# A change to a kernel

A Trainium2 kernel in raw Bass. Each change is traced through the code before it is run; then its result is given, and at the end why.

## The inputs

From the reference program:

~~~python
kernel_name = 'mk_prb_d1_jaxref_r8_047af4'
~~~

The reference program's inputs, by name, type and shape:

~~~text
L0_attn_x: float32 [2, 1024, 128]
L0_attn_qkv_w: float32 [384, 128]
L0_attn_qkv_b: float32 [384]
L0_attn_out_w: float32 [128, 128]
L0_attn_out_b: float32 [128]
L0_ffn_ew: float32 [6, 3]
L0_ffn_act_w: float32 [6]
L0_ffn_We: float32 [20, 128, 128]
L0_ffn_be: float32 [20, 128]
L0_ffn_Wq: float32 [6, 128, 128]
L0_ffn_Wk: float32 [6, 128, 128]
L0_ffn_Wv: float32 [6, 128, 128]
L0_ffn_Wo: float32 [6, 128, 128]
L0_ffn_ln_g: float32 [128]
L0_ffn_ln_b: float32 [128]
~~~

## The kernel

This version passes the check below. Parts that the changes do not touch are left out, as marked.

~~~python
import concourse.bass as bass
from concourse import mybir
from contextlib import ExitStack
F32 = mybir.dt.float32
BF16 = mybir.dt.bfloat16
ACT = mybir.ActivationFunctionType
ALU = mybir.AluOpType
AX = mybir.AxisListType
D = 128
NB, S = 2, 1024
T = NB * S
TT = T // 128
TB = S // 128
CH = 512
NCH = S // CH
HA, DA = 16, 8
HB, DB = 8, 16
NODES, PREV = 6, 5
UP = 8
RING = 4
STAGES = 4
KROW = 96
MROW = KROW
KALL = KROW + 3
STRIP = 32
GQ = 256
VW = 32
LROW = 16
SCALE_A, SCALE_B = DA ** -0.5, DB ** -0.5
# ... lines 30 to 33 left out
def edges():
    first, out = 0, []
    for c in range(NODES):
# ... lines 37 to 40 left out
KEY_TILES = {"A": [[0], [1, 7], [2, 6], [3, 5], [4]], "B": [[j] for j in range(TB)]}
N_TILES = {kind: len(KEY_TILES[kind]) for kind in "AB"}
N_PROBS = {"A": 5, "B": 4}
MT_SLOT = {"A": 1, "B": 3}
def key_tiles(kind, i):
    out, at = [], 0
    for j in KEY_TILES[kind][i]:
        q0 = 128 * j if kind == "A" else 0
        out.append((j, at, q0))
        at += S - q0
    return out
def query_tiles(kind, i):
    if kind == "B":
        return [(i, 0, S)]
    return [(TB - 1 - j, at, at + S - q0) for j, at, q0 in key_tiles(kind, i)]
def width(kind, i):
    return query_tiles(kind, i)[-1][2]
def pieces(kind, i):
    return [(lo, min(lo + CH, width(kind, i))) for lo in range(0, width(kind, i), CH)]
# ... lines 60 to 72 stand in the diff
            (4, 4): ("va", 2), (5, 2): ("va", 3)}
KINDS = ["A0", "AL", "AZ", "B0", "BL", "BE", "T"]
TIMES = {"A0": 1, "AL": NB * HA // UP - 2, "AZ": 1, "B0": 1, "BL": (NODES - 1) * NB, "BE": 1, "T": 1}
EXTRA = {"A0": START_AT, "AL": {}, "AZ": PREP_A_AT, "B0": PREP_AT, "BL": {**NODE_AT, **PREP_AT},
# ... lines 77 to 86 stand in the diff
    if which is None:
        return None
    turns = [0, 2, 3, 5, 6] if which == "A" and kind[0] != "A" else list(range(N_TILES[which]))
    return turns.index(turn) if turn in turns else None
def which_turns(kind):
    return "A" if kind[0] == "A" else "B"
def kind_at(kind, k, lag):
    if k - lag >= 0:
        return None if kind == "T" else kind[0]
    return {"A0": None, "AL": "A", "AZ": "A", "B0": "A", "BL": "B", "BE": "B", "T": "B"}[kind]
class Count:
    def __init__(self, **per):
        self.per = {k: per.get(k, 0) for k in KINDS}
    def before(self, kind, r):
        n = sum(self.per[x] * TIMES[x] for x in KINDS[:KINDS.index(kind)])
        return n + r * self.per[kind] if TIMES[kind] > 1 and self.per[kind] else n
    def after(self, kind, r):
        return self.before(kind, r) + self.per[kind]
# ... lines 105 to 108 left out
PHASES = Count(A0=1, AL=1, AZ=1, B0=1, BL=1, BE=1)
# ... lines 110 to 112 left out
PREPS = Count(AZ=1, B0=1, BL=1)
PREP_STEPS = Count(**{k: len(EXTRA[k]) for k in ("AZ", "B0", "BL")})
NODE_PHASES = Count(BL=1)
NORMS = Count(B0=NB, BL=1, BE=1, T=1)
CUR_COPIES = Count(BL=4)
# ... lines 118 to 120 left out
def added(kind, r, k):
    if k < -3:
        return ADDED.before(kind, r) - (N_TILES[kind_at(kind, 0, 3)] if kind_at(kind, 0, 3) else 0)
    return ADDED.before(kind, r) + steps_before(kind, k + 3, 2)
def piece_no(kind, k, j):
    which = kind_at(kind, k, 2)
    return pieces_before(kind, k) + sum(len(pieces(which, t)) for t in range(j))
def prep_no(kind, what, w):
    return [v for _, v in sorted(EXTRA[kind].items())].index((what, w)) + 1
def dual_attention_kernel(nc, x, w_qk, w_va, w_oa, b_a, out_b, cos, sin, ew, act_w, we_t, we_q,
                          be, wq, wk, wv, wo, ln_g, ln_b, out):
    ctx = ExitStack()
    with ctx:
# ... lines 134 to 139 left out
        qk_dram = {"A": nc.dram_tensor("dram_qk_a", (2, 6, NB * HA * DA, S), BF16).ap(),
                   "B": nc.dram_tensor("dram_qk_b", (2, 6, NB * HB * DB, S), BF16).ap()}
        raw_dram = {"A": nc.dram_tensor("dram_raw_a", (NB * HA, 128, GQ), F32).ap(),
                    "B": nc.dram_tensor("dram_raw_b", (NB * HB, 128, GQ), F32).ap()}
        rec_dram = {"A": nc.dram_tensor("dram_rec_a", (NB, HA, S), F32).ap(),
                    "B": nc.dram_tensor("dram_rec_b", (NB, HB, S), F32).ap()}
        srcT = sb("srcT", [128, NODES * T])
# ... lines 147 to 150 left out
        probs = [sb(f"probs{s}", [128, S]) for s in range(N_PROBS["B"])]
        vtok_a = sb("vtok_a", [128, TT * D])
        vtok_b = sb("vtok_b", [128, NB * TB * D])
        comp = sb("comp", [128, NODES * 5 * D])
        cur = sb("cur", [128, 4 * D])
# ... lines 156 to 159 left out
        ctx_a = sb("ctx_a", [128, T])
        table = sb("table", [128, 2 * S])
        ctx_b = sb("ctx_b", [128, S])
        rec_b = sb("rec_b", [128, S])
        vsrc = sb("vsrc", [128, S])
        full = [sb(f"full{s}", [128, CH]) for s in range(STAGES)]
        parts = [sb(f"parts{s}", [128, 3, CH], BF16) for s in range(STAGES)]
# ... lines 167 to 171 left out
        rope = [sb(f"rope{s}", [128, CH]) for s in range(2)]
# ... lines 173 to 176 left out
        ones_row = sb("ones_row", [1, 128])
        ewb = sb("ewb", [128, NODES * 3])
        actb = sb("actb", [128, NODES])
        be_sb = sb("be_sb", [128, NODES * 3])
        vbias = sb("vbias", [128, NODES * 3])
        row_o = sb("row_o", [1, 128])
        row_n = sb("row_n", [1, 128])
# ... lines 184 to 189 left out
        zeros = sb("zeros", [128, CH])
        fin = sb("fin", [128, T])
        raw_w = srcT[:, 2 * T:5 * T]
        we_t_sb = raw_w[:, 0:NODES * 3 * D]
        we_q_sb = raw_w[:, NODES * 3 * D:NODES * 4 * D]
        w4_sb = raw_w[:, NODES * 4 * D:NODES * 8 * D]
        xn = fin
        exps = {"B": probs, "A": probs + [rec_b]}
        s1 = [pb(f"s1_{n}", [128, S]) for n in range(2)]
        s2 = [pb(f"s2_{n}", [128, CH]) for n in range(2)]
        cps = pb("cps", [128, CH])
        misc = pb("misc", [128, CH])
        sems = ("wqk_in wa_in wb_in dve_const pool_const ln_stats ln_pow xn_ready xt_ps xt_sb dve_order rot_ps rot_done "
                "rope_full rope_hi rope_res rope_mid a_low va_ps va_sb comp_ps comp_sb wo_ready bias_ps bias_used x_ready "
                "cur_ready s1_ready max_done max_parts "
                "mt_ready mrow_sb s2_ready exp_done pv_done ctx_sb vs_ready prep_ps prep_full parts_done v_ready "
                "node_ready vsrc_in sums_in ctx_in rec_ready rec_out rec_in ctx_ready last_ctx xa_ps xa_done fin_ps fin_sb "
                "fin_stats fin_pow out_ready stored")
        (wqk_in, wa_in, wb_in, dve_const, pool_const, ln_stats, ln_pow, xn_ready, xt_ps, xt_sb, dve_order, rot_ps, rot_done,
         rope_full, rope_hi, rope_res, rope_mid, a_low, va_ps, va_sb, comp_ps, comp_sb, wo_ready, bias_ps,
         bias_used, x_ready, cur_ready, s1_ready, max_done,
         max_parts, mt_ready, mrow_sb, s2_ready, exp_done, pv_done, ctx_sb, vs_ready, prep_ps, prep_full,
         parts_done, v_ready, node_ready, vsrc_in, sums_in, ctx_in, rec_ready, rec_out, rec_in, ctx_ready, last_ctx, xa_ps,
         xa_done, fin_ps, fin_sb, fin_stats, fin_pow, out_ready, stored) = [sem(n) for n in sems.split()]
        x_in = [sem(f"x_in{n}") for n in range(NB)]
        qk_in = [sem(f"qk_in{n}") for n in range(RING)]
        ctx_out = [sem(f"ctx_out{n}") for n in range(2)]
        written = sem("written")
        a_written = [sem(f"a_written{n}") for n in range(STAGES)]
        half = [s1[n // 2][:, n % 2 * CH:(n % 2 + 1) * CH] for n in range(4)]
        misc_rows = misc[MROW:KALL, :].bitcast(BF16)
        def need(eng, s, value):
# ... lines 222 to 235 stand in the diff
        def head_row(kind, r, k, b):
            if kind[0] == "A" or kind == "B0" and k < 0:
                return {"A0": 0, "AL": r * UP + UP, "AZ": 3 * UP, "B0": 4 * UP}[kind] + k
            here = {"B0": 0, "BL": b * -1 + 1, "BE": 1, "T": 0}[kind]
            other = {"B0": 1, "BL": b, "BE": 0, "T": 1}[kind]
            return here * HB + k if 0 <= k < UP else other * HB + k % UP
        block = ctx.enter_context(nc.Block())
        @block.sync
        def _(sp):
# ... lines 245 to 261 left out
            sp.dma_start(we_q_sb.rearrange("p (n d) -> p n d", n=NODES),
                         we_q.rearrange("n p d -> p n d")).then_inc(wb_in, 16)
            for n, w in enumerate((wq, wk, wv, wo)):
                sp.dma_start(w4_sb[:, n * NODES * D:(n + 1) * NODES * D].rearrange("p (n d) -> p n d", n=NODES),
# ... lines 266 to 268 left out
            def write_parts(which, n, rows, op, w, done, parts_ready, only=(0, 1, 2)):
                for part in only:
                    lo, hi, step = (Q_ROWS, K_ROWS)[op][part]
                    groups = len(range(lo, hi, step))
                    sp.wait_ge(*parts_ready[part])
                    sp.dma_start(qk_dram[which][op, lo:hi:step, rows, w * CH:(w + 1) * CH
                                                ].rearrange("r p s -> p r s"),
                                 parts[n % STAGES][:, part:part + 1, :].broadcast_to([128, groups, CH])
                                 ).then_inc(done, 16)
            def write_a(n, only=(0, 1, 2)):
                b, w, op = n // (2 * NCH), n // 2 % NCH, n % 2
                write_parts("A", n, slice(b * 128, (b + 1) * 128), op, w, a_written[n % STAGES],
# ... lines 281 to 289 left out
            def load_unit(kind, r, k, b):
                which = "B" if kind[0] == "B" or (kind, k) == ("AZ", UP) else "A"
                row = 0 if (kind, k) == ("AZ", UP) else head_row(kind, r, k, b)
                dims, slot = (DA, DB)[which == "B"], k % RING
                if k < UP:
                    need(sp, pv_done, added(kind, r, k - RING))
                else:
                    need(sp, written, 4 * 3 * 16 * PREPS.after(kind, r))
                for op, dst in ((0, qs[slot]), (1, ks[slot])):
                    sp.dma_start(dst[0:6 * dims, :],
                                 qk_dram[which][op, :, bass.ds(row * dims, dims), :]
# ... lines 301 to 304 left out
            def store(n):
                t0, tiles = FINISH[n]
                sp.wait_ge(out_ready, n + 1)
                sp.dma_start(out.rearrange("(t p) d -> p t d", p=128)[:, t0:t0 + tiles, :],
                             fin[:, t0 * D:(t0 + tiles) * D].rearrange("p (t d) -> p t d", d=D)).then_inc(stored, 16)
            def norm_batches(kind, b):
                return {"B0": [0, 1], "BL": [b], "BE": [0], "T": [1]}.get(kind, [])
            def read_before(kind, r, b, which_of, what):
                which, heads, width = ("A", HA, DA) if kind == "B0" else ("B", HB, DB)
                cols = heads * S // 128
                for n in which_of:
                    batch = norm_batches(kind, b)[n]
                    raw = raw_dram[which][bass.ds(batch * heads, heads), :, :]
                    if what == "sums":
                        sp.dma_start(sums[:, n * cols:(n + 1) * cols],
                                     raw[:, LROW:128:VW, :].rearrange("h g (a n) -> h g a n", n=cols)
                                     ).then_inc(sums_in, 16)
                        continue
                    dst = ctx_a[:, n * S:(n + 1) * S] if which == "A" else ctx_b
                    for g in range(S // GQ):
                        sp.dma_start(dst[:, g * GQ:(g + 1) * GQ], raw[:, g * VW:g * VW + width, :]
                                     ).then_inc(ctx_in, 16)
            def spread_reciprocals(kind, r, b):
                which, heads, width = ("A", HA, DA) if kind == "B0" else ("B", HB, DB)
                cols = heads * S // 128
                sp.wait_ge(rec_ready, NORMS.after(kind, r))
# ... lines 331 to 336 stand in the diff
                    src = rec_dram[which][bass.ds(batch, 1), :, :].rearrange("o h n -> (o h) n")
                    sp.dma_start(dst, src.unsqueeze(1).broadcast_to([heads, width, S])).then_inc(rec_in, 16)
            def phase(kind, r, c, b):
                ph = PHASES.before(kind, r)
                for k in range(STEPS[kind]):
                    u = UP * ph + k
                    if k < UP - 1 and kind != "T":
                        load_unit(kind, r, k + 1, b)
                    if kind_at(kind, k, 3):
                        sp.wait_ge(ctx_sb, u - 2)
                        sp.dma_start(raw_dram[kind_at(kind, k, 3)][bass.ds(head_row(kind, r, k - 3, b), 1), :, :
                                                                   ].rearrange("o p n -> (o p) n"),
                                     csb[(k - 3) % 2][:, :]).then_inc(ctx_out[(k - 3) % 2], 16)
                    if k in READ_AT.get(kind, {}):
                        for s in ctx_out if k == 2 else ():
                            sp.wait_ge(s, 16 * (UP // 2) * ph)
                        sp.wait_ge(prep_ps, PREP_STEPS.before(kind, r))
                        if kind == "T":
                            sp.wait_ge(fin_ps, 2)
# ... lines 356 to 361 stand in the diff
                        write_a(2 * NCH + k - 3)
                    if kind == "A0" and k == UP - 1:
                        for s in a_written:
                            sp.wait_ge(s, 2 * 3 * 16)
                    if kind in PREPARES and k == 5:
                        need(sp, node_ready, 2 * NODE_PHASES.after(kind, r))
                        need(sp, prep_ps, PREP_STEPS.before(kind, r))
                        sp.dma_start(vsrc[:, :], srcT[:, bass.ds((c + 1) // 2 * T + b * S, S)]
# ... lines 370 to 382 stand in the diff
            for s in ctx_out:
                sp.wait_ge(s, 16 * UP // 2 * (NB * HA // UP + NODES * NB))
            sp.wait_ge(written, 4 * 3 * 16 * NODES * NB)
            sp.wait_ge(rec_out, 16 * NORMS.after("T", 0))
        @block.gpsimd
        def _(pool):
            pl = nc.gpsimd
# ... lines 390 to 398 left out
            for n in range(NB):
# ... lines 400 to 406 left out
            pl.memset(ones_row[:, :], 1.0).then_inc(pool_const, 1)
# ... lines 408 to 434 left out
            def phase(kind, r, c, b):
                ph = PHASES.before(kind, r)
                for k in range(STEPS[kind]):
                    u = UP * ph + k
                    if kind_at(kind, k, 1):
                        v, nm, mp = u - 1, neg_max[(k - 1) % 2], mparts[(k - 1) % 2]
                        pool.wait_ge(max_done, MAXIMA.before(kind, r) + (steps_before(kind, k, 0) if k else 0))
# ... lines 442 to 450 left out
                    if kind != "T":
                        which = kind[0]
                        dims = (DA, DB)[which == "B"]
                        batch = {"A0": 0, "AL": r, "AZ": 1, "B0": 0, "BL": b * -1 + 1, "BE": 1}[kind]
                        head = {"AL": (r * -1 + 1) * UP, "AZ": UP}.get(kind, 0) + k
                        need(pool, pv_done, added(kind, r, k - RING))
                        if kind in ("A0", "AL") and k == 0:
                            pool.wait_ge(va_sb, TT // 4 if kind == "AL" else TB // 4)
                        if which == "B":
                            pool.wait_ge(v_ready, NCH * PREPS.before(kind, r))
                        src = (vtok_a, vtok_b)[which == "B"][:, :].rearrange("p (t d) -> p t d", d=D)
                        pl.tensor_copy(vs[k % RING][:, :, 0:dims],
                                       src[:, bass.ds(batch * TB, TB), bass.ds(head * dims, dims)]
# ... lines 464 to 473 left out
                    if kind == "A0" and k == UP - 1:
                        pool.wait_ge(comp_sb, 3 * NODES)
                        pool.wait_ge(bias_used, 2)
                        pl.tensor_copy(cur[:, 0:2 * D], comp[:, 0:2 * D]).then_inc(cur_ready, 1)
                        pl.tensor_copy(cur_bias[:, 0:2], bias_b[:, 0:2]).then_inc(cur_ready, 1)
                    if kind == "BL" and k == 0:
                        pool.wait_ge(mrow_sb, u - 1)
                        pl.tensor_tensor(cur[:, 0:2 * D], comp[:, bass.ds(c * 5 * D, 2 * D)], zeros[:, 0:2 * D],
                                         ALU.add).then_inc(cur_ready, 1)
                        pl.tensor_copy(cur[:, 2 * D:4 * D], comp[:, bass.ds(c * 5 * D - 2 * D, 2 * D)]
                                       ).then_inc(cur_ready, 1)
                        pl.tensor_copy(cur_bias[:, 0:2], bias_b[:, bass.ds(c * 3, 2)]).then_inc(cur_ready, 1)
                        pl.tensor_copy(cur_bias[:, 2:3], bias_b[:, bass.ds(c * 3 - 1, 1)]).then_inc(cur_ready, 1)
                    if kind == "T" and k == 0:
                        deviations(0)
                    if k == NORM_AT.get(kind):
                        pool.wait_ge(rec_in, 16 * NORMS.after(kind, r))
                        pool.wait_ge(ctx_in, 16 * (S // GQ) * NORMS.after(kind, r))
                        if kind == "B0":
                            for n in range(NB):
                                pl.tensor_tensor(ctx_a[:, n * S:(n + 1) * S], ctx_a[:, n * S:(n + 1) * S],
                                                 table[:, n * S:(n + 1) * S], ALU.mult).then_inc(ctx_ready, 1)
                        else:
                            pl.tensor_tensor(ctx_b[:, :], ctx_b[:, :], rec_b[:, :], ALU.mult).then_inc(ctx_ready, 1)
                    for n in CUT_AT[kind].get(k, []):
                        g = 4 * PREPS.before(kind, r) + n
                        f, p = full[n % STAGES], parts[n % STAGES]
                        pool.wait_ge(prep_full, g + 1)
                        pl.tensor_tensor(p[:, 0, :], f[:, :], zeros[:, :], ALU.add).then_inc(parts_done, 1)
                        pool.wait_ge(parts_done, 4 * g + 1)
                        pl.tensor_tensor(f[:, :], f[:, :], p[:, 0, :], ALU.subtract).then_inc(parts_done, 1)
                        pool.wait_ge(parts_done, 4 * g + 2)
# ... lines 506 to 512 stand in the diff
        def _(act):
            def transposed(g):
                act.wait_ge(xt_ps, g + 1)
                nc.scalar.copy(srcT[:, g * CH:(g + 1) * CH], half[g]).then_inc(xt_sb, 1)
            def high_part(n):
                act.wait_ge(rope_full, n + 1)
                need(act, a_written[n % STAGES], 3 * 16 * (n // STAGES))
# ... lines 520 to 523 left out
            def values_a(g):
                act.wait_ge(va_ps, g + 1)
                nc.scalar.copy(vtok_a[:, g * CH:(g + 1) * CH], half[2 + g]).then_inc(va_sb, 1)
            def products(n):
                for w in range(3):
                    act.wait_ge(comp_ps, n + 1)
                    nc.scalar.activation(comp[:, (5 * n + w) * D:(5 * n + w + 1) * D],
# ... lines 531 to 545 left out
            for n in range(2, NODES):
                products(n)
            def phase(kind, r, c, b):
                ph = PHASES.before(kind, r)
                for k in range(STEPS[kind]):
                    u = UP * ph + k
                    for i in range(TURNS[kind]):
# ... lines 553 to 555 left out
                        which = kind_at(kind, k, 2)
                        j = step_at(kind, which, i)
                        if j is not None:
                            x0 = PIECES.before(kind, r) + piece_no(kind, k, j)
                            scale = (SCALE_A, SCALE_B)[which == "B"]
                            buf = exps[which][j % N_PROBS[which]]
                            need(act, pv_done, added(kind, r, k - 3) + j - N_PROBS[which] + 1)
                            for n, (lo, hi) in enumerate(pieces(which, j)):
# ... lines 564 to 567 left out
                        if i == 0 and kind_at(kind, k, 3):
                            act.wait_ge(pv_done, added(kind, r, k - 3))
                            need(act, ctx_out[(k - 3) % 2], 16 * ((UP // 2) * ph + (k - 3) // 2))
# ... lines 571 to 576 left out
                        if done in EXTRA[kind]:
                            extra(kind, r, c, b, ph, *EXTRA[kind][done])
            def extra(kind, r, c, b, ph, what, w):
                preps = PREPS.before(kind, r)
                steps = PREP_STEPS.before(kind, r) + (prep_no(kind, what, w) if kind in PREPARES else 0)
                if what == "node":
                    act.wait_ge(prep_ps, steps)
                    act.wait_ge(cur_ready, CUR_FIRST + CUR_COPIES.after(kind, r))
# ... lines 585 to 591 stand in the diff
                    bias = cur_bias[:, (what == "k"):(what == "k") + 1]
                    nc.scalar.activation(full[n % STAGES][:, :], misc[:, :], ACT.Identity, bias=bias
                                         ).then_inc(prep_full, 1)
                elif what == "v":
                    act.wait_ge(prep_ps, steps)
                    need(act, vs_ready, UP * ph)
                    nc.scalar.copy(vtok_b[:, bass.ds(b * TB * D + w * CH, CH)], misc[:, :]).then_inc(v_ready, 1)
                elif what == "va":
                    act.wait_ge(va_ps, w + 1)
                    nc.scalar.copy(vtok_a[:, w * CH:(w + 1) * CH], misc[:, :]).then_inc(va_sb, 1)
# ... lines 602 to 608 stand in the diff
        @block.vector
        def _(dve):
            ve = nc.vector
            order = [0]
            def after(ins):
                order[0] += 1
                ins.then_inc(dve_order, 1)
                dve.wait_ge(dve_order, order[0])
            def moments(src, t0, tiles):
                for t in range(t0, t0 + tiles):
                    last = ve.bn_stats(stats[:, 6 * t:6 * t + 6], src[:, t * D:(t + 1) * D])
                after(last)
                for t in range(t0, t0 + tiles):
                    last = ve.bn_aggr(mv[:, 2 * t:2 * t + 2], stats[:, 6 * t:6 * t + 6])
                after(last)
# ... lines 624 to 626 left out
            for n in range(NB):
# ... lines 628 to 636 left out
            def turn(m, bank):
# ... lines 638 to 640 left out
                need(dve, rope_full, n)
                ve.scalar_tensor_tensor(rope[h][:, :], bank[:, :], bias_a[:, 2 * op + h:2 * op + h + 1],
                                        table[:, h * S + w * CH:h * S + (w + 1) * CH], ALU.add, ALU.mult
                                        ).then_inc(rot_done, 1)
                if h:
                    dve.wait_ge(rot_done, m + 1)
                    need(dve, a_low, n - STAGES + 1)
# ... lines 648 to 650 left out
            for n in range(2 * NCH):
                for h in range(2):
                    turn(2 * n + h, (s2[0], s2[1], cps, misc)[(2 * n + h) % 4])
# ... lines 654 to 658 left out
            for n in range(NODES):
                ve.tensor_scalar(comp[:, (5 * n + 3) * D:(5 * n + 4) * D], w4_sb[:, (3 * NODES + n) * D:(3 * NODES + n + 1) * D],
                                 actb[:, n:n + 1], None, ALU.mult)
                last = ve.tensor_scalar(comp[:, (5 * n + 4) * D:(5 * n + 5) * D], we_q_sb[:, n * D:(n + 1) * D],
                                        ewb[:, 3 * n:3 * n + 1], None, ALU.mult)
            last.then_inc(wo_ready, 1)
            def biases(w):
                dve.wait_ge(bias_ps, w + 1)
                if w == 0:
                    ve.tensor_tensor(vbias[:, :], misc[:, 0:3 * NODES], ewb[:, :], ALU.mult).then_inc(bias_used, 1)
                    dve.wait_ge(bias_used, 1)
                    after(ve.tensor_copy(bias_b[:, :], vbias[:, :]))
                    after(ve.tensor_tensor(bias_b[:, 2:3 * NODES:3], be_sb[:, 0:3 * NODES:3], ewb[:, 0:3 * NODES:3],
                                           ALU.mult))
                elif w == 1:
                    ve.tensor_tensor(bias_b[:, 2:3 * NODES:3], misc[:, 0:NODES], bias_b[:, 2:3 * NODES:3],
                                     ALU.add).then_inc(bias_used, 1)
                elif w == 2:
                    ve.tensor_tensor(row_o[:, :], misc[0:1, 0:128], row_o[:, :], ALU.add)
                    ve.tensor_copy(row_n[:, :], misc[0:1, 128:256]).then_inc(bias_used, 1)
                else:
                    ve.tensor_tensor(lnb[:, :], misc[:, 0:128], lnb[:, :], ALU.add).then_inc(bias_used, 1)
            biases(0)
            def last_moments(n):
                t0, tiles = FINISH[n]
                dve.wait_ge(fin_sb, (t0 + tiles) // 4)
                moments(fin, t0, tiles)
                ve.tensor_scalar_add(rstd[:, t0:t0 + tiles], mv[:, 2 * t0 + 1:2 * (t0 + tiles):2], EPS_B
                                     ).then_inc(fin_stats, 1)
            def finish(n):
                t0, tiles = FINISH[n]
                dve.wait_ge(fin_pow, n + 1)
                for t in range(t0, t0 + tiles):
                    last = ve.tensor_scalar(fin[:, t * D:(t + 1) * D], fin[:, t * D:(t + 1) * D], mv[:, 2 * t:2 * t + 1],
                                            rstd[:, t:t + 1], ALU.subtract, ALU.mult)
                after(last)
                cols = slice(t0 * D, (t0 + tiles) * D)
                f3 = fin[:, cols].rearrange("p (t d) -> p t d", d=D)
                after(ve.tensor_tensor(f3, f3, lng[:, :].unsqueeze(1).broadcast_to([128, tiles, D]), ALU.mult))
                ve.tensor_tensor(fin[:, cols], fin[:, cols], xtok[:, cols], ALU.add).then_inc(out_ready, 1)
            def phase(kind, r, c, b):
                ph = PHASES.before(kind, r)
# ... lines 701 to 703 left out
                for k in range(STEPS[kind]):
                    u = UP * ph + k
                    for i in range(TURNS[kind]):
                        if kind != "T":
                            if i == 0:
                                need(dve, max_parts, 4 * (u - 1))
                            n = steps_before(kind, k, 0) + i
                            dve.wait_ge(s1_ready, MAXIMA.before(kind, r) + n + 1)
                            for t, lo, hi in query_tiles(kind[0], i):
# ... lines 713 to 719 stand in the diff
                                ve.reciprocal(sums[:, n * cols:(n + 1) * cols], sums[:, n * cols:(n + 1) * cols]
                                              ).then_inc(rec_ready, 1)
                        what, g = EXTRA[kind].get((k, i), ("", 0))
                        if what == "bias":
                            biases(g)
                        if what == "rot":
                            turn(g, misc)
                        if what == "xa":
                            dve.wait_ge(x_ready, 1)
# ... lines 729 to 735 stand in the diff
                cols = slice(w * CH, (w + 1) * CH)
                ve.tensor_tensor(ctx_b[:, cols], ctx_b[:, cols], rec_b[:, cols], ALU.mult).then_inc(last_ctx, 1)
            for n in range(1, len(FINISH)):
                last_moments(n)
            for n in range(1, len(FINISH)):
                finish(n)
        @block.tensor
        def _(pe):
            te = nc.tensor
            def mm(dst, lhsT, rhs, start=True, stop=True):
                return te.matmul(dst, lhsT, rhs, start=start, stop=stop)
            def mm_strips(dst, lhsT, rhs, start=True, stop=True):
                for c0 in range(0, 128, STRIP):
                    last = te.matmul(dst[c0:c0 + STRIP, :], lhsT[:, c0:c0 + STRIP], rhs, start=start, stop=stop,
                                     tile_position=(0, c0))
                return last
            pe.wait_ge(pool_const, 4)
            def transposes(batch):
                for t in range(batch * TB, (batch + 1) * TB):
                    pe.wait_ge(xn_ready, t + 1)
                    last = te.transpose(half[t // 4][:, t % 4 * 128:(t % 4 + 1) * 128], xn[:, t * D:(t + 1) * D],
                                        ident[:, :])
                    if t % 4 == 3:
                        last.then_inc(xt_ps, 1)
            def rotate(m, bank):
                chunk, w = m // 4, m % 4
                mm(bank[:, :], w_a[:, w * D:(w + 1) * D], srcT[:, chunk * CH:(chunk + 1) * CH]).then_inc(rot_ps, 1)
            def values_a(g, bank):
                for t in range(4):
                    last = mm(bank[:, t * D:(t + 1) * D], srcT[:, (4 * g + t) * D:(4 * g + t + 1) * D],
                              w_a[:, 4 * D:5 * D])
                last.then_inc(va_ps, 1)
            def products(n):
                need(pe, va_sb, min(n - 1, 2))
                need(pe, comp_sb, 3 * (n - 3))
                for w in range(3):
                    last = mm(half[n % 4][:, w * D:(w + 1) * D], we_t_sb[:, (3 * n + w) * D:(3 * n + w + 1) * D],
                              w4_sb[:, (w * NODES + n) * D:(w * NODES + n + 1) * D])
                last.then_inc(comp_ps, 1)
            transposes(0)
            pe.wait_ge(wqk_in, 16)
            for m in range(4 * NCH):
                pe.wait_ge(xt_sb, m // 4 + 1)
                need(pe, rot_done, m - 3)
                rotate(m, (s2[0], s2[1], cps, misc)[m % 4])
# ... lines 781 to 791 left out
            def biases(w):
                if w == 0:
                    for n in range(NODES):
                        for x in range(3):
                            last = mm(misc[:, 3 * n + x:3 * n + x + 1],
                                      w4_sb[:, (x * NODES + n) * D:(x * NODES + n + 1) * D],
                                      be_sb[:, 3 * n + x:3 * n + x + 1])
                elif w == 1:
                    pe.wait_ge(bias_used, 1)
                    pe.wait_ge(wo_ready, 1)
                    for n in range(NODES):
                        last = mm(misc[:, n:n + 1], comp[:, (5 * n + 3) * D:(5 * n + 4) * D],
                                  vbias[:, 3 * n + 2:3 * n + 3])
                elif w == 2:
                    mm(misc[0:1, 0:128], bias_a[:, 4:5], w_a[:, 5 * D:6 * D])
                    last = mm(misc[0:1, 128:256], bias_b[:, 3 * NODES - 1:3 * NODES], ident[:, :])
                else:
                    last = mm(misc[:, 0:128], ones_row[:, :], row_o[:, :])
                last.then_inc(bias_ps, 1)
            pe.wait_ge(rot_done, 4 * NCH)
            biases(0)
            for n in range(2, NODES):
                products(n)
            pe.wait_ge(comp_sb, 3 * NODES)
            pe.wait_ge(pool_const, N_CONST)
            def context(which, u, i, k, exp_no):
                pe.wait_ge(exp_done, exp_no)
                if i == 0:
                    need(pe, ctx_sb, u)
                    pe.wait_ge(vs_ready, u + 1)
                for j, at, q0 in key_tiles(which, i):
                    for g in range(q0 // GQ, S // GQ):
                        lo, hi = max(g * GQ, q0), (g + 1) * GQ
                        last = te.matmul(cps[g * VW:(g + 1) * VW, lo - g * GQ:GQ], vs[k % RING][:, j, :],
                                         exps[which][i % N_PROBS[which]][:, at + lo - q0:at + hi - q0],
                                         start=(i == 0), stop=(j == last_tile(which, g)),
                                         tile_position=(0, g * VW))
                last.then_inc(pv_done, 1)
            def release(kind, r, what, w):
                preps = PREPS.before(kind, r)
                if what == "mt":
                    return mrow_sb, UP * PHASES.before(kind, r) + w
# ... lines 834 to 840 stand in the diff
                    return {"bias": bias_used, "rot": rot_done, "va": va_sb}[what], w + 1
                return (xa_done, w + 1) if what == "xa" else (fin_sb, w + 1)
            def bank_free(kind, r, k, i, extra):
                uses = [(u, MT_SLOT[which_turns(kind)], 0, "mt", u) for u in range(STEPS[kind]) if kind_at(kind, u, 1)]
                uses = sorted(uses + [(*at, 1, *v) for at, v in EXTRA[kind].items()])
                n = [x[:3] for x in uses].index((k, i, int(extra)))
                if n:
                    need(pe, *release(kind, r, *uses[n - 1][3:]))
                else:
                    need(pe, mrow_sb, UP * PHASES.before(kind, r) - 1)
            def extra(kind, r, c, b, what, w):
                cols = slice(w * CH, (w + 1) * CH)
# ... lines 853 to 872 stand in the diff
                    biases(w)
                elif what == "rot":
                    pe.wait_ge(xt_sb, w // 4 + 1)
                    rotate(w, misc)
                elif what == "va":
                    values_a(w, misc)
# ... lines 879 to 885 stand in the diff
                    pe.wait_ge(ctx_ready, NORMS.after(kind, r))
                    last_node(0, w, misc, ("skip", "context"))
            def last_node(batch, w, bank, terms):
                at = (5 * (NODES - 1)) * D
                for t in range(4 * w, 4 * w + 4):
# ... lines 891 to 901 stand in the diff
            def phase(kind, r, c, b):
                ph = PHASES.before(kind, r)
                for k in range(STEPS[kind]):
                    u = UP * ph + k
                    which = kind_at(kind, k, 2)
                    for i in range(TURNS[kind]):
                        j = step_at(kind, which, i)
                        if j is not None:
# ... lines 910 to 912 left out
                            for n, (lo, hi) in enumerate(pieces(which, j)):
                                x0 = piece_no(kind, k, j) + n
                                bank = s2[x0 % 2]
                                need(pe, exp_done, PIECES.before(kind, r) + x0 - 1)
                                for t, at, q0 in key_tiles(which, j):
                                    first, end = max(lo, at), min(hi, at + S - q0)
                                    if first >= end:
                                        continue
                                    diagonal = which == "A" and first == at
                                    last = mm_strips(bank[:, first - lo:end - lo], ky[0:KALL, t * 128:(t + 1) * 128],
                                              q[0:KALL, q0 + first - at:q0 + end - at], stop=not diagonal)
                                    if diagonal:
                                        last = mm_strips(bank[:, at - lo:at - lo + 128], ident_h[:, :], mask_k[:, :],
                                                  start=False)
                                last.then_inc(s2_ready, 1)
                        if kind != "T":
# ... lines 929 to 932 left out
                            need(pe, max_done, MAXIMA.before(kind, r) + n - 1)
                            for t, at, end in query_tiles(kind[0], i):
                                for lo, hi in pieces(kind[0], i):
                                    lo, hi = max(lo, at), min(hi, end)
                                    if lo >= hi:
                                        continue
                                    diagonal = kind[0] == "A" and hi == end
                                    last = mm_strips(s1[n % 2][:, lo:hi], q[0:KROW, t * 128:(t + 1) * 128],
                                              ky[0:KROW, lo - at:hi - at], stop=not diagonal)
                                    if diagonal:
                                        last = mm_strips(s1[n % 2][:, end - 128:end], ident_h[:, :], mask_q[:, :],
                                                  start=False)
                            last.then_inc(s1_ready, 1)
                        if i == 0 and kind_at(kind, k, 3):
                            context(kind_at(kind, k, 3), u - 3, N_TILES[kind_at(kind, k, 3)] - 1, k - 3,
                                    PIECES.before(kind, r) + pieces_before(kind, k))
                        elif j:
                            context(which, u - 2, j - 1, k - 2, PIECES.before(kind, r) + piece_no(kind, k, j))
                        if i == MT_SLOT[which_turns(kind)] and kind_at(kind, k, 1):
                            pe.wait_ge(max_parts, 4 * u)
                            bank_free(kind, r, k, i, False)
                            for t in range(TB):
                                last = te.transpose(misc_rows[:, t * 128:(t + 1) * 128],
                                                    mparts[(k - 1) % 2][:, t:3 * TB:TB], ident_h[:, :],
                                                    tile_position=(0, MROW))
                            last.then_inc(mt_ready, 1)
# ... lines 959 to 965 stand in the diff
            for w in range(NCH):
                pe.wait_ge(last_ctx, w + 1)
                last_node(1, w, (misc, s2[0])[w], ("context",))
def rotation_tables():
    import numpy as np
    half = DA // 2
    inv = (1.0 / np.float32(10000.0) ** (np.arange(half, dtype=np.float32) / np.float32(half))).astype(np.float32)
    angles = np.outer(np.arange(S, dtype=np.float32), inv).astype(np.float32)
    cos, sin = np.cos(angles).T, np.sin(angles).T
    cos = np.tile(np.concatenate([cos, cos]), (HA, 1))
    sin = np.tile(np.concatenate([-sin, sin]), (HA, 1))
    return np.ascontiguousarray(cos, dtype=np.float32), np.ascontiguousarray(sin, dtype=np.float32)
def kernel(**inputs):
# ... lines 979 to 982 left out
    swap = np.arange(D).reshape(HA, 2, DA // 2)[:, ::-1].reshape(-1)
# ... lines 984 to 986 left out
    order = np.array([e for node, _ in edges() for e in node])
# ... lines 988 to 1009 left out
    return r.results[0]["out"].reshape(NB, S, D)
~~~

## The check

Each version is built for the chip and then run in the instruction-level simulator with its race detector on. The run must end, and the outputs must be finite and agree with the reference within bounds. A version can fail by a data race, a semaphore race, a deadlock, NaN or inf, wrong values, a read of memory that it has not written, or a refusal by the build. The simulator fills memory that was never written with NaN and refuses most reads of bytes that still belong to an earlier tile.

## Change 1, to the kernel above

~~~diff
--- before.py
+++ after.py
@@ -60,13 +60,13 @@
 def last_tile(kind, g):
     return [j for tiles in KEY_TILES[kind] for j in tiles if kind == "B" or 128 * j < GQ * (g + 1)][-1]
 N_PIECES = {k: sum(len(pieces(k, j)) for j in range(N_TILES[k])) for k in "AB"}
-NODE_AT = {(4, 1): ("node", 0), (4, 5): ("node", 1)}
-PREP_AT = {(4, 7): ("q", 0), (5, 1): ("q", 1), (5, 5): ("k", 0), (5, 7): ("k", 1),
+NODE_AT = {(4, 4): ("node", 0), (4, 6): ("node", 1)}
+PREP_AT = {(1, 1): ("k", 0), (1, 5): ("k", 1), (5, 1): ("q", 0), (5, 5): ("q", 1),
            (6, 1): ("v", 0), (6, 5): ("v", 1)}
-PREP_A_AT = {(2, 2): ("q", 0), (3, 2): ("q", 1), (4, 2): ("k", 0), (5, 2): ("k", 1),
+PREP_A_AT = {(2, 2): ("k", 0), (3, 2): ("k", 1), (4, 2): ("q", 0), (5, 2): ("q", 1),
              (6, 2): ("v", 0), (6, 4): ("v", 1)}
 XA_AT = {(1, 1): ("xa", 0), (1, 5): ("xa", 1), (2, 1): ("xa", 2), (2, 5): ("xa", 3)}
-FIN_AT = {(4, 1): ("fin", 0), (4, 5): ("fin", 1)}
+FIN_AT = {(4, 4): ("fin", 0), (4, 6): ("fin", 1)}
 START_AT = {(0, 0): ("bias", 1), (0, 1): ("bias", 2), (0, 2): ("bias", 3),
             (0, 4): ("rot", 8), (1, 2): ("rot", 9), (1, 4): ("rot", 10), (2, 2): ("rot", 11),
             (2, 4): ("rot", 12), (3, 2): ("rot", 13), (3, 4): ("rot", 14), (4, 2): ("rot", 15),
@@ -77,10 +77,10 @@
          "BE": {**XA_AT, **FIN_AT}, "T": {}}
 PREPARES = ("AZ", "B0", "BL")
 CUT_AT = {**{k: {} for k in ("A0", "AL", "BE", "T")}, "AZ": {3: [0], 4: [1], 5: [2], 6: [3]},
-          "B0": {5: [0, 1], 6: [2, 3]}, "BL": {5: [0, 1], 6: [2, 3]}}
+          "B0": {1: [0], 2: [1], 5: [2], 6: [3]}, "BL": {1: [0], 2: [1], 5: [2], 6: [3]}}
 READ_AT = {"B0": {2: [0], 3: [1]}, "BL": {2: [0]}, "BE": {2: [0]}, "T": {2: [0]}}
 SPREAD_AT = {"B0": 4, "BL": 3, "BE": 3, "T": 2}
-NORM_AT = {"B0": 7, "BL": 3, "BE": 3}
+NORM_AT = {"B0": 7, "BL": 4, "BE": 4}
 STEPS = {k: 3 if k == "T" else UP for k in KINDS}
 TURNS = {k: N_TILES["A"] if k[0] == "A" else TB for k in KINDS}
 def step_at(kind, which, turn):
@@ -222,14 +222,14 @@
             if isinstance(value, int) and value <= 0:
                 return
             eng.wait_ge(s, value)
-        def walk(eng, phase):
+        def walk(phase):
             phase("A0", 0, 0, 0)
-            with eng.Fori(0, TIMES["AL"]) as r:
+            for r in range(TIMES["AL"]):
                 phase("AL", r, 0, 0)
             phase("AZ", 0, 0, 0)
             phase("B0", 0, 0, 1)
-            with eng.Fori(1, NODES) as c:
-                with eng.Fori(0, NB) as b:
+            for c in range(1, NODES):
+                for b in range(NB):
                     phase("BL", (c - 1) * NB + b, c, b)
             phase("BE", 0, 0, 0)
             phase("T", 0, 0, 1)
@@ -331,6 +331,8 @@
                 for n, batch in enumerate(norm_batches(kind, b)):
                     sp.dma_start(rec_dram[which][bass.ds(batch, 1), :, :].rearrange("o h (a n) -> (o h a) n", n=cols),
                                  sums[:, n * cols:(n + 1) * cols]).then_inc(rec_out, 16)
+            def read_reciprocals(kind, r, b):
+                which, heads, width = ("A", HA, DA) if kind == "B0" else ("B", HB, DB)
                 sp.wait_ge(rec_out, 16 * NORMS.after(kind, r))
                 for n, batch in enumerate(norm_batches(kind, b)):
                     dst = table[:, n * S:(n + 1) * S] if which == "A" else rec_b[:, :]
@@ -356,6 +358,8 @@
                         read_before(kind, r, b, READ_AT[kind][k], "sums")
                     if k == SPREAD_AT.get(kind):
                         spread_reciprocals(kind, r, b)
+                    if k == SPREAD_AT.get(kind):
+                        read_reciprocals(kind, r, b)
                     if k in READ_AT.get(kind, {}):
                         read_before(kind, r, b, READ_AT[kind][k], "contexts")
                     if kind == "A0" and 3 <= k < 3 + 2 * NCH:
@@ -370,13 +374,13 @@
                                      ).then_inc(vsrc_in, 16)
                     for n in CUT_AT[kind].get(k, []):
                         g = 4 * PREPS.before(kind, r) + n
-                        write_parts("B", n, bass.ds(b * 128, 128), n // 2, n % 2, written,
+                        write_parts("B", n, bass.ds(b * 128, 128), 1 - n // 2, n % 2, written,
                                     [(parts_done, 4 * g + 1), (parts_done, 4 * g + 3), (parts_done, 4 * g + 4)])
                     if k == UP - 1 and kind not in ("BE", "T"):
                         load_unit(kind, r, UP, b)
                     if kind == "T" and k == 1:
                         store(0)
-            walk(sp, phase)
+            walk(phase)
             for n in range(1, len(FINISH)):
                 store(n)
             sp.wait_ge(stored, 16 * len(FINISH))
@@ -506,7 +510,7 @@
                         pl.tensor_tensor(p[:, 1, :], f[:, :], zeros[:, :], ALU.add).then_inc(parts_done, 1)
                         pool.wait_ge(parts_done, 4 * g + 3)
                         pl.tensor_tensor(p[:, 2, :], f[:, :], p[:, 1, :], ALU.subtract).then_inc(parts_done, 1)
-            walk(pool, phase)
+            walk(phase)
             for n in range(1, len(FINISH)):
                 deviations(n)
         @block.scalar
@@ -585,7 +589,7 @@
                     nc.scalar.activation(srcT[:, bass.ds(c * T + b * S + w * CH, CH)], misc[:, :], ACT.Identity,
                                          bias=cur_bias[:, 2:3]).then_inc(node_ready, 1)
                 elif what in ("q", "k"):
-                    n = 2 * (what == "k") + w
+                    n = 2 * (what == "q") + w
                     act.wait_ge(prep_ps, steps)
                     act.wait_ge(cur_ready, CUR_FIRST + CUR_COPIES.after(kind, r))
                     need(act, written, 4 * 3 * 16 * preps)
@@ -602,7 +606,7 @@
                 elif what == "fin":
                     act.wait_ge(fin_ps, w + 1)
                     nc.scalar.copy(fin[:, w * CH:(w + 1) * CH], misc[:, :]).then_inc(fin_sb, 1)
-            walk(act, phase)
+            walk(phase)
             for w in range(NCH):
                 act.wait_ge(fin_ps, NCH + w + 1)
                 nc.scalar.copy(fin[:, S + w * CH:S + (w + 1) * CH], (misc, s2[0])[w][:, :]).then_inc(fin_sb, 1)
@@ -713,7 +717,7 @@
                                 last = ve.tensor_reduce(neg_max[k % 2][:, t:t + 1], s1[n % 2][:, lo:hi], AX.X,
                                                         ALU.max, negate=True)
                             last.then_inc(max_done, 1)
-                        if NORMS.per[kind] and (k, i) == ((2, 7) if kind == "T" else (SPREAD_AT[kind], 1)):
+                        if NORMS.per[kind] and (k, i) == ((2, 7) if kind == "T" else (SPREAD_AT[kind], 0)):
                             dve.wait_ge(sums_in, 16 * NORMS.after(kind, r))
                             cols = (HA if kind == "B0" else HB) * S // 128
                             for n in range(NORMS.per[kind]):
@@ -729,7 +733,7 @@
                             dve.wait_ge(xa_ps, g + 1)
                             ve.tensor_tensor(xtok[:, g * CH:(g + 1) * CH], misc[:, :], xtok[:, g * CH:(g + 1) * CH],
                                              ALU.add).then_inc(xa_done, 1)
-            walk(dve, phase)
+            walk(phase)
             for w in range(NCH):
                 dve.wait_ge(rec_in, 16 * NORMS.after("T", 0))
                 dve.wait_ge(ctx_in, 16 * (S // GQ) * NORMS.after("T", 0))
@@ -834,7 +838,7 @@
                 if what == "node":
                     return node_ready, 2 * NODE_PHASES.before(kind, r) + w + 1
                 if what in ("q", "k"):
-                    return prep_full, 4 * preps + 2 * (what == "k") + w + 1
+                    return prep_full, 4 * preps + 2 * (what == "q") + w + 1
                 if what == "v":
                     return v_ready, NCH * preps + w + 1
                 if what in ("bias", "rot", "va"):
@@ -853,20 +857,20 @@
                 if what == "node":
                     pe.wait_ge(ctx_ready, NORMS.after(kind, r))
                     pe.wait_ge(cur_ready, CUR_FIRST + CUR_COPIES.after(kind, r))
-                    mm(misc[:, :], cur[:, 2 * D:3 * D], ctx_b[:, cols], stop=False)
-                    mm(misc[:, :], cur[:, 3 * D:4 * D], srcT[:, bass.ds((c - 1) * T + b * S + w * CH, CH)],
-                       start=False).then_inc(prep_ps, 1)
+                    mm_strips(misc[:, :], cur[:, 2 * D:3 * D], ctx_b[:, cols], stop=False)
+                    mm_strips(misc[:, :], cur[:, 3 * D:4 * D], srcT[:, bass.ds((c - 1) * T + b * S + w * CH, CH)],
+                              start=False).then_inc(prep_ps, 1)
                 elif what in ("q", "k"):
                     op = int(what == "k")
-                    need(pe, node_ready, 2 * NODE_PHASES.before(kind, r) + (1 if (what, w) == ("q", 0) else 2)
-                         if NODE_PHASES.per[kind] else 0)
+                    if NODE_PHASES.per[kind] and what == "q":
+                        pe.wait_ge(node_ready, 2 * NODE_PHASES.before(kind, r) + w + 1)
                     pe.wait_ge(cur_ready, CUR_FIRST + CUR_COPIES.after(kind, r))
                     at = (c // PREV if op else c) * T + b * S + w * CH
-                    mm(misc[:, :], cur[:, op * D:(op + 1) * D], srcT[:, bass.ds(at, CH)]).then_inc(prep_ps, 1)
+                    mm_strips(misc[:, :], cur[:, op * D:(op + 1) * D], srcT[:, bass.ds(at, CH)]).then_inc(prep_ps, 1)
                 elif what == "v":
                     pe.wait_ge(vsrc_in, 16 * PREPS.after(kind, r))
                     for t in range(4):
-                        last = mm(misc[:, t * D:(t + 1) * D], vsrc[:, w * CH + t * 128:w * CH + (t + 1) * 128],
+                        last = mm_strips(misc[:, t * D:(t + 1) * D], vsrc[:, w * CH + t * 128:w * CH + (t + 1) * 128],
                                   comp[:, bass.ds(c * 5 * D + 2 * D, D)])
                     last.then_inc(prep_ps, 1)
                 elif what == "bias":
@@ -879,7 +883,7 @@
                 elif what == "xa":
                     pe.wait_ge(ctx_ready, NB)
                     for t in range(4):
-                        last = mm(misc[:, t * D:(t + 1) * D], ctx_a[:, (4 * w + t) * 128:(4 * w + t + 1) * 128],
+                        last = mm_strips(misc[:, t * D:(t + 1) * D], ctx_a[:, (4 * w + t) * 128:(4 * w + t + 1) * 128],
                                   w_a[:, 5 * D:6 * D])
                     last.then_inc(xa_ps, 1)
                 else:
@@ -891,11 +895,11 @@
                     dst, tok = bank[:, t % 4 * D:(t % 4 + 1) * D], slice(t * 128, (t + 1) * 128)
                     src = (NODES - 1) * T + batch * S + t * 128
                     if "skip" in terms:
-                        mm(dst, srcT[:, src:src + 128], comp[:, at + 4 * D:at + 5 * D],
+                        mm_strips(dst, srcT[:, src:src + 128], comp[:, at + 4 * D:at + 5 * D],
                            start="context" in terms or t % 4 == 0, stop=False)
-                        mm(dst, ones_row[:, :], row_n[:, :], start=False, stop=False)
+                        mm_strips(dst, ones_row[:, :], row_n[:, :], start=False, stop=False)
                     if "context" in terms:
-                        last = mm(dst, ctx_b[:, tok], comp[:, at + 3 * D:at + 4 * D], start=False,
+                        last = mm_strips(dst, ctx_b[:, tok], comp[:, at + 3 * D:at + 4 * D], start=False,
                                   stop="skip" in terms or t % 4 == 3)
                 if "context" in terms:
                     last.then_inc(fin_ps, 1)
@@ -959,7 +963,7 @@
                         if (k, i) in EXTRA[kind]:
                             bank_free(kind, r, k, i, True)
                             extra(kind, r, c, b, *EXTRA[kind][k, i])
-            walk(pe, phase)
+            walk(phase)
             pe.wait_ge(fin_sb, NCH)
             for w in range(NCH):
                 last_node(1, w, (misc, s2[0])[w], ("skip",))
~~~

### Trace

1. The hunks in order.
- Schedule tables: node/fin move to (4,4),(4,6). In B0/BL, k comes first at (1,1),(1,5), with q at (5,1),(5,5). AZ swaps q and k. All of these use PSUM `misc`.
- `CUT_AT` B0/BL becomes 1:[0], 2:[1], 5:[2], 6:[3]. `NORM_AT` BL/BE goes 3→4.
- `walk`: `Fori` becomes Python `range` on all engines.
- The reciprocal spread is split in two functions, called back to back (`rec_out`, `rec_in`).
- SP: the written op becomes `1 - n // 2` into `qk_dram["B"]`.
- ACT: `n = 2 * (what == "q") + w` picks `full`.
- DVE: the reciprocal moves to turn 0.
- PE: `release` index; k loses its `node_ready` wait; many `mm` become `mm_strips`.

2. Stage numbering. ACT gives k stages 0,1 and q stages 2,3. SP writes op `1 - n // 2`: n=0,1 gives 1 and n=2,3 gives 0. PE uses `op = int(what == "k")`, so op 1 is k. `w = n % 2` is unchanged. `release` returns `4*preps + 2*(what=="q") + w + 1`: k0→1, k1→2, q0→3, q1→4, in issue order. Pool waits `prep_full, g + 1` in the same order. The numbering agrees in AZ, B0 and BL.

3. `prep_no` sorts EXTRA. BL gives k0=1, k1=2, node0=3, node1=4, q0=5, q1=6, v0=7, v1=8, which is PE issue order. AZ's order is k0,k1,q0,q1,v0,v1 and its cuts at 3,4,5,6 take stages 0..3 after turns (2,2),(3,2),(4,2),(5,2). Consistent.

4. `misc` handover in BL. Merged uses: (0,3) mt, (1,1) k0, (1,3) mt, (1,5) k1, (2,3) mt, (3,3) mt, (4,3) mt, (4,4) node0, (4,6) node1, (5,1) q0, (5,3) mt, (5,5) q1, and so on. No key collides with turn 3. At (4,4) PE waits `mrow_sb` 8ph+4. At (4,6) it waits `node_ready` 2r+1, at (5,1) 2r+2. Every reuse waits for the previous reader. In BE, (4,4) fin follows the mt of (4,3) and (4,6) waits `fin_sb` 1. The line placing ACT's `done` is left out; AZ already has an extra one turn after its mt ((2,1) then (2,2)), the same spacing as (4,3),(4,4).

5. Does k still read written bytes without the `node_ready` wait? `at = (c // PREV if op else c) * T`: for c=1..4 the source is slot 0, the normalised input. For c=5 it is slot 1, written by node c=1. PE waited for exactly those with `pe.wait_ge(node_ready, 2 * NODE_PHASES.before(kind, r) + w + 1)` before q of c=1, both batches, eight phases earlier. q of chunk w reads slot c chunk w, and waits w+1. Closed.

6. `cur` for k at (1,1). PE waits `CUR_FIRST + CUR_COPIES.after(kind, r)`; Pool makes the four copies at BL step 0 after `mrow_sb, u - 1`. That count needs the mt of step 7, turn 3 of the phase before, which PE issues after q1 (5,5), node and v; matmuls complete in order. Old weight reads are therefore over. For `cur_bias`, ACT's reads of q1 and node precede that row copy on its FIFO queue, if the left-out incrementer of `mrow_sb` is ACT, as its place suggests.

7. DRAM overwrite: the K of batch b is now written at steps 1 and 2. BL processes batch `b * -1 + 1` and writes rows `b * 128`. For r=0 (c=1,b=0) rows 0..127 were read by B0's units 0..7, the last load issued at B0 step 6. Could that load still be reading? The write waits `parts_done, 4*g+1`, from Pool after `prep_full`, from ACT after `prep_ps`, from PE at (1,1). PE by then has run the unit-7 scores of the previous phase, which consume `qs`/`ks` (its `qk_in` wait is in left-out lines, but the scores cannot run without it). The load at step 7 (`load_unit(kind, r, UP, b)`) takes the other batch's rows. A middle trip, r=5 (b=1), and the last, r=9 (b=1), alternate the same way. Ordered.

8. `full`/`parts` reuse and the `written` count. ACT needs `written` 192*preps before k0. SP already held at step 7 of the earlier phase on `4 * 3 * 16 * PREPS.after`, so no new increment can stand in for an old one. The final wait is 192*12 and PREPS total 1+1+10=12. As the Trainium skill says of DMA semaphores, only a full count proves landing; here that full count is what is awaited.

9. Deadlock at the early cuts. SP step 1 issues `load_unit` for unit 2 and the context store first, then waits for parts. Pool step 1 does max parts and the vs copy before waiting `prep_full`. PE at (1,1) needs unit 1 (loaded at SP step 0), `mrow_sb` of (0,3) and the cur copies. ACT needs PE only. Cut 1 at step 2 needs PE (1,5), with unit 2 already requested. No edge returns to the waiting engines' later steps.

10. Normalisation chain in BL. SP step 2 reads sums before its cut 1; DVE at (3,0) waits `sums_in`; SP step 3 spreads and reads back; Pool step 4 multiplies after `rec_in`, `ctx_in`; PE (4,4) waits `ctx_ready`. Pool's step-4 work before it needs maxima of step 3, which PE has issued. In B0 DVE waits at (4,0) for 32, supplied by SP steps 2 and 3. SP step 5 waits `2 * NODE_PHASES.after`, from PE (4,6), and loads unit 6 first. `ctx_b` and `rec_b` are overwritten only after `prep_ps` of all former phases, hence after the node products. No cycle.

11. `mm_strips` on new operands. Each strip writes 32 partitions at quadrant c0 from 32 stationary columns. The skill's PSUM page gives a zero region of bank × quadrants written, so each strip clears its own quadrant. Node: four starting strips, then four accumulating ones; right. v and xa: four column blocks each with start, none accumulating later. `last_node` with both terms: start, row_n, context are complete for one t before the next start. Skip only: start at t%4==0 clears each quadrant, later blocks overwrite clear bits, the later context adds. Contraction of 1 with `ones_row` starts at row 0; fp32 operands with a column position already occur in `context`. All tiles share row 0, so no different-row-tile conflict. `last` is the final strip and matmuls complete in order.

12. Unrolling. TIMES AL=2, BL=10: r=0..9 matches `(c - 1) * NB + b`. `bass.ds` takes integers, `need` drops values ≤0, and semaphore targets are the former numbers. Program length grows on every engine; nothing shown sets a limit.

13. Weighing: no fault found. The riskiest new access is the early K write into `qk_dram["B"]`, closed by the `parts_done, 4 * g + 1` wait chained through PE's (1,1) product. Residual risk lies in left-out ACT lines and in the K=1 column-tiled product. The forecast is a pass.

Verdict before the run: it passes the check (chance of passing: 80 in 100).

### Result

The version passed the check.

## Why change 1 passed

A near version deadlocked:

~~~text
DeadlockException: Deadlock detected!
simulate(): machine quiescent with 17 timeline(s) still parked — deadlock:
  core 0 I-1868: parked on SemWait { wait: SyncWait { sync_type: semaphore, id: 138, ant_name: Some("prep_full"), wait_mode: sem_ge_imm, wait_value: Some(9), wait_reg: None }, receive_overhead_ns: 35 }
  core 0 I-20044: parked on SemWait { wait: SyncWait { sync_type: semaphore, id: 141, ant_name: Some("node_ready"), wait_mode: sem_ge_imm, wait_value: Some(2), wait_reg: None }, receive_overhead_ns: 12 }
[cut]
~~~

From that version to this one:

~~~diff
--- before.py
+++ after.py
@@ -863,6 +863,6 @@
                 elif what in ("q", "k"):
                     op = int(what == "k")
-                    need(pe, node_ready, 2 * NODE_PHASES.before(kind, r) + (1 if (what, w) == ("q", 0) else 2)
-                         if NODE_PHASES.per[kind] else 0)
+                    if NODE_PHASES.per[kind] and what == "q":
+                        pe.wait_ge(node_ready, 2 * NODE_PHASES.before(kind, r) + w + 1)
                     pe.wait_ge(cur_ready, CUR_FIRST + CUR_COPIES.after(kind, r))
                     at = (c // PREV if op else c) * T + b * S + w * CH
~~~

The change moves BL's k products to (1,1) and (1,5), ahead of the node products at (4,4) and (4,6). It holds because `if NODE_PHASES.per[kind] and what == "q":` leaves k without a `node_ready` wait.

The near version's `need(pe, node_ready, ...)` asked for 2 in the first BL phase (2·0+2) at k0. Only ACT's copy of the node product raises `node_ready`, and PE issues that product later in the same stream. PE would thus wait on its own later work. The message fits: a wait on `node_ready` at 2, likely PE's, and one on `prep_full` at 9. The latter is likely Pool's cut 0 in that phase: `PREPS.before` is 2, so g=8 and g+1=9.

Dropping the wait is sound because k does not read the slot being built. `c // PREV` gives slot 0 for c=1 to 4 and slot 1 for c=5. PE had already waited for slot 1 before the q products of c=1, in the phases r=0 and r=1; k of c=5 runs at r=8 and r=9. q still reads slot c, and each chunk waits `w + 1`.

The rule comes from the code and the message: an engine's in-order stream must not wait for a count that depends on its own later instruction.

The trace in hindsight. Step 5 decided it: it tied k's source to `c // PREV` and found slot 1 covered eight phases earlier (r=0 to r=8, r=1 to r=9). Step 9 looked for a cycle but did not name the removed `node_ready` wait as the one that would have closed it.

Step 9 is false at "ACT needs PE only": before k, ACT also waits on `cur_ready`, raised by Pool at step 0, and on `written`, raised by SP's DMAs and already awaited at the earlier phase's step 7. Its conclusion stands.

Steps 4 and 6 rested on left-out ACT lines, as step 13 admits; step 11 took the operands' fp32 type from a left-out allocator. The pass settles for the checker the doubts about the early K write and the column-tiled product with a contraction of 1; on a chip, not run.

To carry over. When a product is moved earlier in an engine's stream, recheck each wait it carries: a wait for a count raised only through that engine's later work cannot stay as it is, and it may be dropped only if the operand read is ordered without it, here by an earlier wait.
